# A change to a kernel

A Trainium2 kernel in Tile for eight cores. Each change is traced through the code before it is run; then its result is given, and at the end why.

## The inputs

From the reference program:

~~~python
kernel_name = 'mk_adaln_d1_jaxref_r4_345ef3'
~~~

The reference program's inputs, by name, type and shape, before any split over the cores:

~~~text
L0_attn_x: bfloat16 [16, 512, 256]
L0_attn_w_qkv: bfloat16 [256, 768]
L0_attn_w_proj: bfloat16 [256, 256]
L0_attn_b_proj: bfloat16 [256]
L0_ffn_router_weight: bfloat16 [16, 256]
L0_ffn_router_bias: bfloat16 [16]
L0_ffn_w_gate: bfloat16 [16, 128, 256]
L0_ffn_w_up: bfloat16 [16, 128, 256]
L0_ffn_w_down: bfloat16 [16, 256, 128]
L0_c: bfloat16 [16, 256]
L0_wmod: bfloat16 [256, 1536]
~~~

## The kernel

This version passes the check below. Parts that the changes do not touch are left out, as marked.

~~~python
from contextlib import ExitStack
import numpy as np
import concourse.tile as tile
from concourse import mybir
F32 = mybir.dt.float32
BF = mybir.dt.bfloat16
ALU = mybir.AluOpType
AF = mybir.ActivationFunctionType
SHARD = ("core_a", "core_b", "hbm")
GROUPS = [list(range(8))]
NB, S, D, H, E = 2, 512, 256, 16, 16
def input_shard_spec():
    return {
        "L0_attn_x": (SHARD, None, None),
        "L0_c": (SHARD, None),
        "L0_ffn_w_gate": (SHARD, None, None),
        "L0_ffn_w_up": (SHARD, None, None),
        "L0_ffn_w_down": (SHARD, None, None),
    }
def _trig():
    inv = (1.0 / np.float32(10000.0) ** (np.arange(0, 16, 2, dtype=np.float32) / np.float32(16))).astype(np.float32)
    ang = (np.arange(S, dtype=np.float32)[None, :] * inv[:, None]).astype(np.float32)
    c, s = np.cos(ang), np.sin(ang)
    full = np.tile(np.concatenate([c, c, s, s], 0), (4, 1)).astype(np.float32)
    odd = (np.arange(128) // 32 % 2)[:, None]
    return np.concatenate([full, full * (1 - odd), full * odd], 1).astype(np.float32)
def _fold():
    r = np.arange(128)
    return ((r[:, None] // 32 == r[None, :] // 32) & (r[:, None] % 16 == r[None, :] % 16)).astype(np.float32)
CHUNKS = [(0, 0), (0, 1), (1, 0), (1, 1)]
def kernel(tc, ins, outs):
    nc = tc.nc
    V, G, A, T = nc.vector, nc.gpsimd, nc.scalar, nc.tensor
    x_in, c_in = ins["L0_attn_x"], ins["L0_c"]
    out = outs[0]
    out_v = out[:, :, :].rearrange("(r b) (c t p) f -> b c t p r f", b=2, c=2, t=2, p=128)
    npbf = mybir.dt.np(BF)
    trig_d = nc.inline_tensor(_trig(), name="trig_tab")
    fold_d = nc.inline_tensor(_fold().astype(npbf), name="fold_tab")
    id_d = nc.inline_tensor(np.eye(128, dtype=np.float32), name="ident_tab")
    idb_d = nc.inline_tensor(np.eye(128).astype(npbf), name="identb_tab")
    with ExitStack() as ctx:
        cst = ctx.enter_context(tc.tile_pool(name="cst", bufs=1))
        wrk = ctx.enter_context(tc.tile_pool(name="wrk", bufs=2))
        ppool = ctx.enter_context(tc.tile_pool(name="ppool", bufs=1))
        early = ExitStack()
        erl = early.enter_context(tc.tile_pool(name="erl", bufs=1))
        dram = ctx.enter_context(tc.tile_pool(name="dram", bufs=1, space=tile.bass.MemoryType.DRAM))
        ps = ctx.enter_context(tc.psum_pool(name="ps", bufs=1))
        xt = [cst.tile([128, 4, D], BF, name=f"xt{b}") for b in range(NB)]
        ct = cst.tile([128, 2, 2], BF, name="ct")
        idf = cst.tile([128, 128], F32, name="idf")
        wmod = erl.tile([128, 2, 1536], BF, name="wmod")
        wqkv = erl.tile([128, 2, 768], BF, name="wqkv")
        trig = erl.tile([128, 3, S], F32, name="trig")
        fold = cst.tile([128, 128], BF, name="fold")
        wmod_v = ins["L0_wmod"][:, :].rearrange("(k p) n -> p k n", p=128)
        wqkv_v = ins["L0_attn_w_qkv"][:, :].rearrange("(k p) n -> p k n", p=128)
# ... lines 59 to 63 left out
        A.dma_start(out=wmod[:, :, 0:512], in_=wmod_v[:, :, 0:512])
        nc.sync.dma_start(out=wqkv[:, :, 0:512], in_=wqkv_v[:, :, 0:512])
        idb = cst.tile([128, 128], BF, name="idb")
        nc.sync.dma_start(out=idb[:], in_=idb_d[:, :])
        A.dma_start(out=trig[:].rearrange("p a s -> p (a s)"), in_=trig_d[:, :])
        nc.sync.dma_start(out=fold[:], in_=fold_d[:, :])
        nc.sync.dma_start(out=idf[:], in_=id_d[:, :])
        nc.sync.dma_start(out=xt[1][:], in_=x_in[1].rearrange("(t p) f -> p t f", p=128))
        nc.sync.dma_start(out=wmod[:, :, 512:1536], in_=wmod_v[:, :, 512:1536])
        nc.sync.dma_start(out=wqkv[:, :, 512:768], in_=wqkv_v[:, :, 512:768])
        wg = erl.tile([128, 2, D], BF, name="wg")
        nc.sync.dma_start(out=wg[:], in_=ins["L0_ffn_w_gate"][:, :, :].rearrange("e i h -> i e h"))
        wu = erl.tile([128, 2, D], BF, name="wu")
        nc.sync.dma_start(out=wu[:], in_=ins["L0_ffn_w_up"][:, :, :].rearrange("e i h -> i e h"))
        wd = erl.tile([128, 2, 2, 128], BF, name="wd")
        for j in range(2):
            nc.sync.dma_start(out=wd[:, j], in_=ins["L0_ffn_w_down"][j].rearrange("(k p) i -> p k i", p=128))
        wproj = cst.tile([128, 2, D], BF, name="wproj")
        nc.sync.dma_start(out=wproj[:], in_=ins["L0_attn_w_proj"][:, :].rearrange("(k p) n -> p k n", p=128))
        bproj = cst.tile([128, D], BF, name="bproj")
        nc.sync.dma_start(out=bproj[:], in_=ins["L0_attn_b_proj"][:].partition_broadcast(128))
        rw = cst.tile([16, D], BF, name="rw")
        nc.sync.dma_start(out=rw[:], in_=ins["L0_ffn_router_weight"][:, :])
        rbias = cst.tile([128, E], BF, name="rbias")
        nc.sync.dma_start(out=rbias[:], in_=ins["L0_ffn_router_bias"][:].partition_broadcast(128))
        wmine = cst.tile([128, 2, 6, 128], BF, name="wmine")
        wall = cst.tile([128, 8, 2, 6, 128], BF, name="wall")
        wall_f = wall[:].rearrange("p r j q i -> p r (j q i)")
        ev = {(b, c): [cst.tile([128, 8, D if c else 2 * D], BF, name=f"ev{b}{c}{t}") if (b, c) == (1, 1) else
                       dram.tile([8, 128, 2 * D], BF, name=f"ev{b}{c}{t}") for t in range(1 + (b and c))] for b, c in CHUNKS}
        okall = cst.tile([128, 8, 16], F32, name="okall")
# ... lines 95 to 97 left out
        wz = erl.tile([128, 512], BF, name="wz")
        V.memset(wz[:], 0.0)
        wps = ps.tile([128, 512], F32, tag="b7", name="wps")
        for i in range(20):
            T.matmul(wps[:], lhsT=wz[:, 0:128], rhs=wz[:], start=True, stop=True)
        mhalf = cst.tile([128, 4], F32, name="mhalf")
        G.memset(mhalf[:], -0.5)
        onesf = cst.tile([128, 128], F32, name="onesf")
        G.memset(onesf[:], 1.0)
        s64 = cst.tile([128, 128], BF, name="s64")
        G.memset(s64[:], 1.0 / 64)
        modT = cst.tile([128, 12, 2], F32, name="modT")
        def layernorm_stats(src4, n, nm):
            st = wrk.tile([128, n, 6], F32, tag=f"st{n}", name=f"st_{nm}")
            mv = wrk.tile([128, n, 2], F32, tag=f"mv{n}", name=f"mv_{nm}")
            rs = wrk.tile([128, n], F32, tag=f"rs{n}", name=f"rs_{nm}")
            for t in range(n):
                V.bn_stats(st[:, t], src4[:, t])
                V.bn_aggr(mv[:, t], st[:, t])
            V.tensor_scalar(rs[:], mv[:, :, 1], 1e-5, None, ALU.add)
            G.tensor_tensor(rs[:], rs[:], mhalf[:, :n], ALU.pow)
            return mv, rs
        parts = cst.tile([128, 2, 3, 2], BF, name="parts")
        def silu_parts():
            th = cst.tile([128, 4], F32, name="th")
            sc = cst.tile([128, 2, 2], F32, name="sc")
            r1 = cst.tile([128, 2, 2], F32, name="r1")
# ... lines 125 to 139 left out
        def modulation(kinds):
            k0, n = kinds[0], len(kinds)
            box = []
            def pe():
                mps = etile([128, 2 * n, 3, 2], F32, f"mps{k0}")
                box.append(mps)
                for i in range(2 * n):
                    col = k0 * 256 + i * 128
                    for k in range(2):
                        T.matmul(mps[:, i].rearrange("p a b -> p (a b)"), lhsT=wmod[:, k, col:col + 128],
                                 rhs=parts[:, k].rearrange("p a b -> p (a b)"), start=k == 0, stop=k == 1)
            def ev():
                V.tensor_reduce(modT[:, 2 * k0:2 * k0 + 2 * n], box[0][:].rearrange("p i a b -> p i b a"),
                                mybir.AxisListType.X, ALU.add)
                for i in (1, 4):
                    if i in kinds:
                        V.tensor_scalar(modT[:, 2 * i:2 * i + 2], modT[:, 2 * i:2 * i + 2], 1.0, None, ALU.add)
                for i in (2, 5):
                    if i in kinds:
                        g = modT[:, 2 * i:2 * i + 2]
                        mag, sgn = (wrk.tile([128, 2, 2], F32, tag=f"{n}", name=f"{n}{i}") for n in ("mag", "sgn"))
                        V.tensor_scalar(sgn[:], g, 0.0, 0.5, ALU.is_ge, ALU.subtract)
                        V.scalar_tensor_tensor(mag[:], g, -1.0, g, ALU.mult, ALU.max)
                        V.tensor_scalar(mag[:], mag[:], 0.25, 2.0, ALU.max, ALU.mult)
                        V.tensor_mul(g, mag[:], sgn[:])
            return [(pe, ev)]
        wqk = erl.tile([128, 2, 32, 32], BF, name="wqk")
        wv4 = wqkv[:, :, 0:512].rearrange("p k (h d) -> p k h d", d=16)
        hT, QT, KT, VV = [], [], [], []
        etag, enum = [0], ["b4", "b5", "b6", "b7"]
        def etile(shape, dt, name):
            etag[0] = (etag[0] + 1) % len(enum)
            return ps.tile(shape, dt, tag=enum[etag[0]], name=name)
        def rotated_weights():
            for k in range(2):
                yield V.tensor_copy(wqk[:, k, :, 0:16], wv4[:, k])
                yield V.tensor_scalar(wqk[:, k, :, 16:24], wv4[:, k, :, 8:16], -1.0, None, ALU.mult)
                yield V.tensor_copy(wqk[:, k, :, 24:32], wv4[:, k, :, 0:8])
        def normed(b, mv, rs):
            hn = erl.tile([128, 4, D], BF, tag="hn", name=f"hn{b}")
            for t in range(4):
                V.tensor_scalar(hn[:, t], xt[b][:, t], mv[:, t, 0:1], rs[:, t:t + 1], ALU.subtract, ALU.mult)
            return hn
        def project_h(b, hn):
            ht = erl.tile([128, 2, S], BF, name=f"hT{b}")
            hT.append(ht)
            QT.append(cst.tile([128, 4, S], BF, name=f"QT{b}"))
            KT.append(cst.tile([128, 4, 2, S], BF, name=f"KT{b}"))
            def unit(f):
                box = []
                def pe():
                    pt = etile([128, 4, 128], BF, f"pt{b}{f}")
                    box.append(pt)
                    for t in range(4):
                        T.transpose(pt[:, t], hn[:, t, f * 128:(f + 1) * 128], idb[:])
                def ev():
                    pt = box[0]
                    dst = ht[:, f].rearrange("p (t q) -> p t q", t=4)
                    if f == 0:
                        A.activation(dst, pt[:], AF.Identity, scale=modT[:, 2 + f, b:b + 1], bias=modT[:, f, b:b + 1])
                    else:
                        V.tensor_scalar(dst, pt[:], modT[:, 2 + f, b:b + 1], modT[:, f, b:b + 1], ALU.mult, ALU.add)
                return pe, ev
            return [unit(0), unit(1)]
        def project_qk(b):
            ht = hT[b]
            def proj(g, qk):
                box = []
                def pe():
                    p1 = etile([128, S], F32, f"pq{b}{g}{qk}")
                    box.append(p1)
                    hh = qk * 16 + g * 4
                    for k in range(2):
                        T.matmul(p1[:], lhsT=wqk[:, k, hh:hh + 4, :].rearrange("p h d -> p (h d)"),
                                 rhs=ht[:, k], start=k == 0, stop=k == 1)
                def ev():
                    if qk == 1:
                        V.tensor_mul(KT[b][:, g], box[0][:].unsqueeze(1).to_broadcast([128, 2, S]), trig[:, 1:3])
                    else:
                        aq[g] = erl.tile([128, S], BF, tag="aq", name=f"aq{b}{g}", bufs=2)
                        V.tensor_mul(aq[g][:], box[0][:], trig[:, 0])
                return pe, ev
            def fold_unit(g):
                box = []
                def pe():
                    p2 = etile([128, S], F32, f"pf{b}{g}")
                    box.append(p2)
                    T.matmul(p2[:], lhsT=fold[:], rhs=aq[g][:], start=True, stop=True)
                def ev():
                    (A.copy if b == 0 else V.tensor_copy)(QT[b][:, g], box[0][:])
                return pe, ev
            aq = {}
            u = [proj(0, 0), proj(0, 1)]
            for g in range(4):
                if g < 3:
                    u += [proj(g + 1, 0)]
                u += [fold_unit(g)]
                if g < 3:
                    u += [proj(g + 1, 1)]
            return u
        def project_v(b):
            ht = hT[b]
            vt = cst.tile([128, 4, H, 17], BF, name=f"V{b}")
            G.memset(vt[:, :, :, 16:17], 1.0)
            VV.append(vt)
            def unit(t2):
                box = []
                def pe():
                    p1 = etile([128, 2, D], F32, f"pv{b}{t2}")
                    box.append(p1)
                    for t in range(2):
                        q0 = (t2 * 2 + t) * 128
                        for k in range(2):
                            T.matmul(p1[:, t], lhsT=ht[:, k, q0:q0 + 128], rhs=wqkv[:, k, 512:768],
                                     start=k == 0, stop=k == 1)
                def ev():
                    V.tensor_copy(vt[:, t2 * 2:t2 * 2 + 2, :, 0:16], box[0][:].rearrange("p t (h d) -> p t h d", d=16))
                return pe, ev
            return [unit(0), unit(1)]
        gaw, gbb, bgs = [], [], []
        x1 = [cst.tile([128, 4, D], F32, name=f"x1_{b}") for b in range(NB)]
        def gates(b):
            box, dgs = [], []
            def pre():
                for i, kind in enumerate((2, 5)):
                    for f in range(2):
                        dg = wrk.tile([128, 128], F32, tag="dg", name=f"dg{b}{i}{f}", bufs=4)
                        V.tensor_scalar(dg[:], idf[:], modT[:, 2 * kind + f, b:b + 1], None, ALU.mult)
                        dgs.append(dg)
            def pe():
                gp = etile([128, 2, D], F32, f"gp{b}")
                box.append(gp)
                for i in range(2):
                    for f in range(2):
                        T.matmul(gp[:, i, f * 128:(f + 1) * 128], lhsT=onesf[:], rhs=dgs[2 * i + f][:], start=True, stop=True)
            def ev():
                g2 = cst.tile([128, 2, D], F32, name=f"gate{b}")
                A.copy(g2[:], box[0][:])
                box.append(g2)
                gbb.append(g2)
            def ev2():
                g2 = box[1]
                wp = cst.tile([128, 2, D], BF, name=f"wp{b}")
                for k in range(2):
                    V.tensor_mul(wp[:, k], wproj[:, k], g2[:, 0])
                bg = wrk.tile([128, D], F32, tag="bg", name=f"bg{b}")
                V.tensor_mul(bg[:], bproj[:], g2[:, 0])
                bgc = cst.tile([128, D], BF, name=f"bgc{b}")
                G.tensor_copy(bgc[:], bg[:])
                G.tensor_sub(bg[64:128], bg[64:128], bgc[64:128])
                G.tensor_copy(bgc[64:128], bg[64:128])
                bgs.append(bgc)
                gaw.append(wp)
            return [(None, pre), (pe, ev), (None, ev2)]
        def weights():
            def unit(j, part):
                box = []
                def pe():
                    p1 = etile([128, 3, 128], BF, f"pw{j}{part}")
                    box.append(p1)
                    for n in range(3):
                        q = part * 3 + n
                        src = (wg[:, j, (q % 2) * 128:(q % 2 + 1) * 128] if q < 2 else
                               wu[:, j, (q % 2) * 128:(q % 2 + 1) * 128] if q < 4 else wd[:, j, q % 2])
                        T.transpose(p1[:, n], src, idb[:])
                def ev():
                    V.tensor_copy(wmine[:, j, part * 3:part * 3 + 3], box[0][:])
                return pe, ev
            def send():
                inc = cc.remote_dma_broadcast_einops(wall_f, wmine[:].rearrange("p j q i -> p (j q i)"),
                                                     remote_sem=cc.sems[0], repeat="R p f -> S p R f")
                cc.wait_inc(cc.sems[0], inc, acquire=[wall_f])
            return [unit(j, part) for j in range(2) for part in range(2)] + [(None, send)]
        rwT = cst.tile([128, 2, E], F32, name="rwT")
        rbias_f = cst.tile([128, E], F32, name="rbias_f")
        gs8 = cst.tile([128, 2, 8], F32, name="gs8")
        G.memset(gs8[:], -1e30)
        def router_weights():
            box = []
            def pe():
                p1 = etile([128, 2, E], BF, "prw")
                box.append(p1)
                for f in range(2):
                    T.transpose(p1[:, f], rw[:, f * 128:(f + 1) * 128], idb[0:16, 0:16])
            def ev():
                V.tensor_copy(rwT[:], box[0][:])
                V.tensor_copy(rbias_f[:], rbias[:])
            return [(pe, ev)]
        h2b, cbc, cb_dma, sgs, P, where = {}, {}, {}, {}, {}, {}
        recs = cst.tile([128, 8, H], F32, name="recs")
        flag = cst.tile([1, 1], mybir.dt.int32, name="flag")
        def check():
            rf = recs[:].rearrange("p t h -> p (t h)")
            cl = wrk.tile([128, 128], F32, tag="dg", name="chk_cl", bufs=4)
            okm = cst.tile([128, 1], F32, name="okm")
# ... lines 335 to 338 left out
            cp = ps.tile([128, 1], F32, tag="b4", name="chk_ps")
            T.matmul(cp[:], lhsT=onesf[:], rhs=okm[:], start=True, stop=True)
            yield
            okc = cst.tile([128, 16], F32, name="okc")
# ... lines 343 to 347 left out
        def settle():
            low = cst.tile([1, 1], F32, name="low")
            V.tensor_reduce(low[:], okall[0:1].rearrange("p r f -> p (r f)"), mybir.AxisListType.X, ALU.min)
            V.tensor_scalar(flag[:], low[:], 127.5, None, ALU.is_lt)
        def exact_probabilities(b, c):
            for g in range(4):
                for hp in range(2):
                    for n, bu in enumerate(bursts_of(c)):
                        used = bu[-1][3] + bu[-1][2]
                        P[b, c, 2 * g + hp, n] = ppool.tile([128, 2, used], BF, tag=f"P{c}", bufs=8 if c == 0 else 16,
                                                            name=f"Px{b}{c}{g}{hp}{n}")
                    for i in range(2):
                        r = 64 * hp + 32 * i
                        for tt in range(2):
                            qt = 2 * c + tt
                            w = (qt + 1) * 128
                            s = gu_tile("w0", [128, 512], F32)
                            T.matmul(s[:, :w], lhsT=QT[b][r:r + 32, g, qt * 128:w], rhs=KT[b][r:r + 32, g, i, :w],
                                     start=True, stop=True)
                            sf = mw.tile([128, 512], F32, tag="tn", name=f"sx{nc.get_next_instruction_name()}")
                            V.tensor_copy(sf[:, :w], s[:, :w])
                            G.affine_select(sf[:, w - 128:w], sf[:, w - 128:w], [[-1, 128]], ALU.is_ge, -1e30,
                                            base=0, channel_multiplier=1)
                            mxr = wrk.tile([128, 1], F32, tag="mxr", name=f"mx{nc.get_next_instruction_name()}")
                            V.tensor_reduce(mxr[:], sf[:, :w], mybir.AxisListType.X, ALU.max)
                            V.tensor_scalar(mxr[:], mxr[:], -0.25, None, ALU.mult)
                            pe = mw.tile([128, 512], BF, tag="a2", name=f"pe{nc.get_next_instruction_name()}", bufs=3)
                            A.activation(pe[:, :w], sf[:, :w], AF.Exp, scale=0.25, bias=mxr[:])
                            tp = gu_tile("w1", [128, 4, 128], BF)
                            for kt in range(qt + 1):
                                T.transpose(tp[:, kt], pe[:, kt * 128:(kt + 1) * 128], idb[:])
                                n, q0, off = where[c, kt]
                                d = off + qt * 128 - q0
                                V.tensor_copy(P[b, c, 2 * g + hp, n][:, i, d:d + 128], tp[:, kt])
        def gu_tile(tag, shape, dt):
            return pW.tile(shape, dt, tag=tag, name=f"x{nc.get_next_instruction_name()}")
        def bursts_of(c):
            if c == 0:
                return [[(0, 0, 256, 0), (1, 128, 128, 256)]]
            return [[(0, 256, 256, 0), (1, 256, 256, 256)], [(2, 256, 256, 0), (3, 384, 128, 256)]]
        for c in range(2):
            for n, bu in enumerate(bursts_of(c)):
                for kt, q0, nq, off in bu:
                    where[c, kt] = (n, q0, off)
        sturn = [0]
        def burst(b, c, g, hp, n, tag=None):
# ... lines 394 to 396 left out
            s = pS.tile([128, 2, 512], F32, tag=tag or f"s{sturn[0]}", name=f"s{b}{c}{g}{hp}{n}")
            for kt, q0, nq, off in bu:
                for i in range(2):
                    r = 64 * hp
                    T.matmul(s[:, i, off:off + nq], lhsT=KT[b][r:r + 64, g, i, kt * 128:(kt + 1) * 128],
                             rhs=QT[b][r:r + 64, g, q0:q0 + nq], start=True, stop=True)
            def rest():
                p = ppool.tile([128, 2, used], BF, tag=f"P{c}", name=f"P{b}{c}{g}{hp}{n}", bufs=8 if c == 0 else 16)
                A.activation(p[:], s[:, :, :used], AF.Exp, scale=0.25)
                for kt, q0, nq, off in bu:
                    if kt >= 2 * c:
                        d = off + kt * 128 - q0
                        G.affine_select(p[:, :, d:d + 128], p[:, :, d:d + 128], [[0, 2], [1, 128]],
                                        ALU.is_ge, 0.0, base=0, channel_multiplier=-1)
                P[b, c, 2 * g + hp, n] = p
            return rest
        def bursts(b, c, tags):
            todo = [(g, hp, n) for g in range(4) for hp in range(2) for n in range(c + 1)]
            if len(tags) == 1:
                for k, t in enumerate(todo):
                    rest = burst(b, c, *t, tags[0])
                    yield
                    rest()
                    yield
                return
            rest = burst(b, c, *todo[0], tags[0])
            for k in range(len(todo)):
                after = burst(b, c, *todo[k + 1], tags[(k + 1) % 2]) if k + 1 < len(todo) else None
                yield
                rest()
                rest = after
                yield
        shared = {}
        def chain(b, c, tt, mt=None):
            if (b, c) not in shared:
                shared[b, c] = (wrk.tile([128, 2, 256], F32, tag="h2f", name=f"h2f{b}{c}"),
                                wrk.tile([128, 2, 256], BF, tag="h2b", name=f"h2b{b}{c}", bufs=4),
                                wrk.tile([128, 2, E], F32, tag="r_sg", name=f"r_sg{b}{c}"))
# ... lines 435 to 438 left out
            pv = ps.tile([128, H, 17], F32, tag=mt, name=f"pv{b}{qt}")
# ... lines 440 to 454 left out
            o = wrk.tile([128, H, 16], BF, tag="o", name=f"o{b}{qt}")
            V.tensor_mul(o[:], pv[:, :, 0:16], rec.unsqueeze(2).to_broadcast([128, H, 16]))
            yield
            ot_ps = ps.tile([128, 2, 128], BF, tag=mt, name=f"otp{b}{qt}")
# ... lines 459 to 462 left out
            ot = wrk.tile([128, 2, 128], BF, tag="ot", name=f"ot{b}{qt}")
            V.tensor_copy(ot[:], ot_ps[:])
            yield
            pj = ps.tile([128, 1, D], F32, tag=mt, name=f"pj{b}{qt}")
# ... lines 467 to 472 left out
            st = wrk.tile([128, 1, 6], F32, tag="st1", name=f"st_{nm}")
            mv = wrk.tile([128, 2], F32, tag="mv1", name=f"mv_{nm}")
            rs = wrk.tile([128, 1], F32, tag="rs1", name=f"rs_{nm}")
# ... lines 476 to 479 left out
            G.tensor_tensor(rs[:], rs[:], mhalf[:, :1], ALU.pow)
            V.tensor_copy(x1[b][:, qt], pj[:, 0])
            yield
            h2n = wrk.tile([128, D], F32, tag="h2n", name=f"h2n{b}{qt}")
            V.tensor_scalar(h2n[:], pj[:, 0], mv[:, 0:1], rs[:, 0:1], ALU.subtract, ALU.mult)
            yield
            hp = ps.tile([128, 2, 128], F32, tag=mt, name=f"hp{b}{qt}")
            for f in range(2):
                T.transpose(hp[:, f], h2n[:, f * 128:(f + 1) * 128], idf[:])
            yield
            A.activation(hf[:, 0, tt * 128:(tt + 1) * 128], hp[:, 0], AF.Identity,
                         scale=modT[:, 8, b:b + 1], bias=modT[:, 6, b:b + 1])
            V.tensor_scalar(hf[:, 1, tt * 128:(tt + 1) * 128], hp[:, 1], modT[:, 9, b:b + 1], modT[:, 7, b:b + 1],
                            ALU.mult, ALU.add)
            yield
            lp = ps.tile([128, E], F32, tag=mt, name=f"lp{b}{qt}")
            for f in range(2):
                T.matmul(lp[:], lhsT=hf[:, f, tt * 128:(tt + 1) * 128], rhs=rwT[:, f], start=f == 0, stop=f == 1)
            G.tensor_copy(hb[:, :, tt * 128:(tt + 1) * 128], hf[:, :, tt * 128:(tt + 1) * 128])
            yield
            A.activation(sg[:, tt], lp[:], AF.Exp, scale=-1.0)
            yield
        def router(b, c):
            sg = sgs[b, c]
            def small(shape, nm, dt=F32):
                return wrk.tile(shape, dt, tag=f"r_{nm}", name=f"r_{nm}{b}{c}")
            V.tensor_scalar(sg[:], sg[:], 1.0, None, ALU.add)
            V.reciprocal(sg[:], sg[:])
            ss = small([128, 8, 4], "ss")
            V.tensor_add(ss[:].rearrange("p (t g) d -> p t (g d)", t=2), sg[:],
                         rbias_f[:].unsqueeze(1).to_broadcast([128, 2, E]))
            mx, s3 = small([128, 8, 2], "mx"), small([128, 8, 3], "s3")
            V.tensor_tensor(mx[:], ss[:, :, 0:2], ss[:, :, 2:4], ALU.max)
            V.tensor_add(s3[:, :, 0:2], ss[:, :, 0:2], ss[:, :, 2:4])
            V.tensor_add(s3[:, :, 2:3], mx[:, :, 0:1], mx[:, :, 1:2])
            yield
            V.tensor_reduce(gs8[:, :, 0:4], s3[:].rearrange("p (t g) d -> p t g d", t=2), mybir.AxisListType.X, ALU.max)
            g8, t8 = small([128, 2, 8], "g8"), small([128, 2, 8], "t8")
            pen, mk = small([128, 2, 4], "pen"), small([128, 2, E], "mk")
            wr, wsum = small([128, 2, E], "wr"), small([128, 2], "ws")
            for tt in range(2):
                V.max(g8[:, tt], gs8[:, tt])
            for tt in range(2):
                V.tensor_scalar(pen[:, tt], gs8[:, tt, 0:4], g8[:, tt, 1:2], -1e9, ALU.is_lt, ALU.mult)
            yield
            V.tensor_add(mk[:].rearrange("p t (g d) -> p (t g) d", d=4), ss[:],
                         pen[:].rearrange("p t g -> p (t g)").unsqueeze(2).to_broadcast([128, 8, 4]))
            for tt in range(2):
                V.max(t8[:, tt], mk[:, tt])
            for tt in range(2):
                V.scalar_tensor_tensor(wr[:, tt], mk[:, tt], t8[:, tt, 3:4], sg[:, tt], ALU.is_ge, ALU.mult,
                                       accum_out=wsum[:, tt:tt + 1])
            yield
            V.tensor_scalar(wsum[:], wsum[:], 1e-20, None, ALU.add)
            V.reciprocal(wsum[:], wsum[:])
            wb = small([128, 2, E], "wb", BF)
            for tt in range(2):
                V.tensor_scalar(wb[:, tt], wr[:, tt], wsum[:, tt:tt + 1], 1.25, ALU.mult, ALU.mult)
            cd = dram.tile([16, 256], BF, name=f"cd{b}{c}")
            for tt in range(2):
                nc.sync.dma_start(out=cd[:, tt * 128:(tt + 1) * 128].rearrange("e p -> p e"), in_=wb[:, tt])
            cb = mw.tile([128, E, 256], BF, tag="cb", name=f"cb{b}{c}", bufs=4)
            nc.sync.dma_start(out=cb[:].rearrange("p e q -> p (e q)"),
                              in_=cd[:].rearrange("e q -> (e q)").partition_broadcast(128))
            cbc[b, c] = cb
            yield
        cx = [cc]
        class Piece:
            def __init__(self, b, c, tiles, acc_tag):
                self.b, self.c, self.tiles, self.acc_tag = b, c, tiles, acc_tag
                self.q0, self.w = tiles[0] * 128, len(tiles) * 128
                self.nm = f"{b}{c}{tiles[0]}"
        class Group:
            def __init__(self, p, e, n, last=False):
                self.p, self.e, self.n, self.last = p, e, n, last
            def m1(self, gp, up):
                self.half(0, gp)
                self.half(1, up)
            def half(self, q, dst):
                p, e, n, w = self.p, self.e, self.n, self.p.w
                if q:
                    self.up = dst
                else:
                    self.gp = dst
                if True:
                    for j in range(n):
                        for k in range(2):
                            T.matmul(dst[:, j * w:(j + 1) * w], lhsT=wall[:, (e + j) // 2, (e + j) % 2, q * 2 + k],
                                     rhs=h2b[p.b, p.c][:, k, p.q0:p.q0 + w], start=k == 0, stop=k == 1)
            def tanh(self):
                self.m, self.id = self.n * self.p.w, f"{self.p.nm}{self.e}"
                self.tn = mw.tile([128, 512], F32, tag="tn", name=f"tn{self.id}")
                A.activation(self.tn[:, :self.m], self.gp, AF.Tanh, scale=0.5)
            def gate(self):
                self.gate1()
                self.gate2()
            def gate1(self):
                m = self.m
                self.a1 = mw.tile([128, 512], F32, tag="a1", name=f"a1{self.id}")
                V.scalar_tensor_tensor(self.a1[:, :m], self.tn[:, :m], 1.0, self.gp, ALU.add, ALU.mult)
            def gate2(self):
                m = self.m
                self.a2 = mw.tile([128, 512], BF, tag="a2", name=f"a2{self.id}", bufs=3)
                V.tensor_mul(self.a2[:, :m], self.a1[:, :m], self.up)
            def route(self):
                p, m = self.p, self.m
                self.a3 = mw.tile([128, 512], BF, tag="a3", name=f"a3{self.id}", bufs=5)
                (V if self.last else G).tensor_mul(
                    self.a3[:, :m].rearrange("p (e q) -> p e q", q=p.w), self.a2[:, :m].rearrange("p (e q) -> p e q", q=p.w),
                    cbc[p.b, p.c][:, self.e:self.e + self.n, p.q0:p.q0 + p.w])
            def m3(self):
                p, e = self.p, self.e
                if e == 0:
                    p.acc = ps.tile([128, len(p.tiles), D], F32, tag=p.acc_tag, name=f"acc{p.nm}{nc.get_next_instruction_name()}")
                for j in range(self.n):
                    for i in range(len(p.tiles)):
                        T.matmul(p.acc[:, i], lhsT=self.a3[:, j * p.w + i * 128:j * p.w + (i + 1) * 128],
                                 rhs=wall[:, (e + j) // 2, (e + j) % 2, 4:6].rearrange("p a i -> p (a i)"),
                                 start=(e == 0 and j == 0 and i == 0), stop=(e + j == E - 1), skip_group_check=True)
                return e + self.n == E
        def result(p):
            nt, b, c = len(p.tiles), p.b, p.c
            yt = wrk.tile([128, nt, D], F32, tag=f"yt{nt}", name=f"yt{p.nm}", bufs=1)
            V.tensor_mul(yt[:], p.acc[:], gbb[b][:, 1:2].to_broadcast([128, nt, D]))
            p.mo = wrk.tile([128, nt, D], BF, tag=f"mo{nt}", name=f"mo{p.nm}", bufs=3 if nt == 2 else 2)
            t0 = 2 * c + p.tiles[0]
            V.tensor_add(p.mo[:], yt[:], x1[b][:, t0:t0 + nt])
        def send(p):
            nt, b, c = len(p.tiles), p.b, p.c
            piece = p.tiles[0] if nt == 1 else 0
            d, sem = ev[b, c][piece], cx[0].sems[1 + CHUNKS.index((b, c)) + piece]
            inc = cx[0].remote_dma_broadcast_einops(d[:], p.mo[:].rearrange("p t f -> p (t f)"), remote_sem=sem,
                                                    repeat="R p f -> S p R f" if b and c else "R p f -> S R p f")
            cx[0].wait_inc(sem, inc, acquire=[d[:]])
            for i, tt in enumerate(p.tiles):
                src = d[:, :, i * D:(i + 1) * D]
                nc.sync.dma_start(out=out_v[b, c, tt], in_=src if b and c else src.rearrange("r p f -> p r f"))
        def groups_of(p):
            n = 512 // p.w
            return [Group(p, e, n) for e in range(0, E, n)]
        def every(*gens):
            for g in gens:
                yield from g
        def units(todo):
            back = None
            for pe, evac in todo:
                if back:
                    back()
                if pe:
                    pe()
                back = evac
                yield
            back()
            yield
        def hold(gen):
            while mw is None:
                yield
            yield from gen
        active, mw = [], None
        def spawn(gen, delay=0):
            active.append([delay, gen])
        def beats(n=None):
            while active and (n is None or n > 0):
                for it in list(active):
                    if it[0] > 0:
                        it[0] -= 1
                    else:
                        try:
                            next(it[1])
                        except StopIteration:
                            active.remove(it)
                if n is not None:
                    n -= 1
        with tc.manual_schedule(engines={mybir.EngineType.DVE}):
# ... lines 654 to 656 left out
            for pe, evac in modulation([0, 1]) + project_h(0, hn0):
                pe()
                evac()
            st1 = layernorm_stats(xt[1], 4, "a1")
        psS = ExitStack()
        pS = psS.enter_context(tc.psum_pool(name="pS", bufs=1))
        ET = mybir.EngineType
        manual = ExitStack()
        manual.enter_context(tc.manual_schedule(engines={ET.PE, ET.Activation, ET.DVE, ET.Pool}))
        hn1 = []
        def later_h():
            hn1.append(normed(1, *st1))
        first = project_qk(0) + project_v(0) + modulation([2, 3, 4, 5])
        spawn(units(first))
        spawn(bursts(0, 0, ["s0", "s1"]), 5)
        beats(len(first) + 1)
        enum[:] = ["b6", "b7"]
        rest1 = gates(0) + weights() + router_weights() + [(None, later_h)]
        spawn(units(rest1))
        beats(5 + 16 - len(first) - 1)
        def second():
            yield from units(project_h(1, hn1[0]))
            yield from units(project_qk(1) + project_v(1) + gates(1))
        n1 = len(rest1) + 1 - (5 + 16 - len(first) - 1)
        spawn(second(), n1)
        spawn(chain(0, 0, 0), 2)
        spawn(every(chain(0, 0, 1), hold(router(0, 0))), 4)
        spawn(bursts(0, 1, ["s0", "s1"]))
        beats(32)
        early.close()
        mw = ctx.enter_context(tc.tile_pool(name="mw", bufs=2, reuse_waits="tile"))
        spawn(chain(0, 1, 0))
        spawn(every(chain(0, 1, 1), router(0, 1)), 2)
        spawn(bursts(1, 0, ["s0", "s1"]))
        beats(16)
        pieces = [Piece(0, 0, [0, 1], "b7"), Piece(0, 1, [0, 1], "b7"), Piece(1, 0, [0, 1], "b6"),
                  Piece(1, 1, [0], "b7"), Piece(1, 1, [1], "b6")]
        todo = [g for p in pieces for g in groups_of(p)]
        for g in todo[-2:]:
            g.last = True
        inflight, closing, sending, last = [], [], [], []
        def finish_pieces():
            if sending:
                send(sending.pop(0))
            if closing:
                p = closing.pop(0)
                result(p)
                sending.append(p)
        def close(g):
            if g.m3():
                closing.append(g.p)
        def slow_moe(plan):
            k = 0
            for on in plan:
                g = None
                if on:
                    g = todo.pop(0)
                    if k % 2 and k > 2:
                        g.half(0, ps.tile([128, 512], F32, tag="b5", name=f"gs{k}")[:])
                        g.half(1, ps.tile([128, 512], F32, tag="b6", name=f"us{k}")[:])
                    else:
                        t = pS.tile([128, 2, 512], F32, tag="s1", name=f"gs{k}")
                        g.m1(t[:, 0], t[:, 1])
                    k += 1
                if last:
                    h = last.pop()
                    h.gate()
                    h.route()
                    inflight.append(h)
                yield
                if g:
                    g.tanh()
                    last.append(g)
                if len(inflight) > 2 or not on and inflight:
                    close(inflight.pop(0))
                finish_pieces()
                yield
        spawn(every(chain(1, 0, 0, "b4"), chain(1, 0, 1, "b4"), router(1, 0)), 4)
        spawn(bursts(1, 1, ["s0"]))
        spawn(slow_moe([1, 1, 1, 0] * 3 + [1, 1]), 4)
        beats(32)
        psS.close()
        pW = ctx.enter_context(tc.psum_pool(name="pW", bufs=1, reuse_waits="tile"))
        turn, count = [0], [0]
        def gu(w, wide):
            count[0] += 1
            turn[0] = (turn[0] + 1) % (3 if wide else 2)
            pool, tag = ((pW, "w0"), (pW, "w2"), (ps, "b4"))[turn[0]]
            g, u = (pool.tile([128, 512], F32, tag=f"{tag[0]}{int(tag[1]) + i}", name=f"gu{count[0]}{i}") for i in range(2))
            return g[:], u[:]
        spawn(chain(1, 1, 0))
        spawn(every(chain(1, 1, 1), router(1, 1), check()), 2)
        while todo:
            wide = not active
            beats(1)
            g = todo.pop(0)
            gp, up = gu(g.p.w, wide)
            h = last.pop() if last else None
            g.half(0, gp)
            if h:
                h.gate1()
            beats(1)
            g.half(1, up)
            g.tanh()
            if h:
                h.gate2()
                h.route()
                inflight.append(h)
            last.append(g)
            finish_pieces()
            while len(inflight) > 2:
                close(inflight.pop(0))
        h = last.pop()
        h.gate()
        h.route()
# ... lines 772 to 780 left out
        with tc.If(unsafe != 0):
            with tc.collective(replica_groups=GROUPS, sems=6, shared_outs=[t[:] for bc in CHUNKS for t in ev[bc]]) as again:
                cx[0] = again
                for b, c in CHUNKS:
                    exact_probabilities(b, c)
                    shared.pop((b, c))
                    for tt in range(2):
                        for _ in chain(b, c, tt):
                            pass
                    for _ in router(b, c):
                        pass
                    for piece in ([[0], [1]] if b and c else [[0, 1]]):
                        p = Piece(b, c, piece, "b6")
                        for g in groups_of(p):
                            g.m1(*gu(p.w, False))
                            g.tanh()
                            g.gate()
                            g.route()
                            g.m3()
# ... lines 800 to 802 left out
~~~

## The check

Each version is built for the chip and then run in the instruction-level simulator with its race detector on. The run must end, and the outputs must be finite and agree with the reference within bounds. A version can fail by a data race, a semaphore race, a deadlock, NaN or inf, wrong values, a read of memory that it has not written, or a refusal by the build. The simulator fills memory that was never written with NaN and refuses most reads of bytes that still belong to an earlier tile. Tile gives a tile its slot at its first write; tiles of one tag take their slots in the order in which the code first writes them, while other ready work may be reordered; a deadlock over slots is found when the kernel is built.

## Change 1, to the kernel above

~~~diff
--- before.py
+++ after.py
@@ -21,9 +21,10 @@
     inv = (1.0 / np.float32(10000.0) ** (np.arange(0, 16, 2, dtype=np.float32) / np.float32(16))).astype(np.float32)
     ang = (np.arange(S, dtype=np.float32)[None, :] * inv[:, None]).astype(np.float32)
     c, s = np.cos(ang), np.sin(ang)
-    full = np.tile(np.concatenate([c, c, s, s], 0), (4, 1)).astype(np.float32)
-    odd = (np.arange(128) // 32 % 2)[:, None]
-    return np.concatenate([full, full * (1 - odd), full * odd], 1).astype(np.float32)
+    return np.tile(np.concatenate([c, c, s, s], 0), (4, 1)).astype(np.float32)
+def _parity():
+    odd = np.arange(128) // 32 % 2
+    return np.stack([1 - odd, odd], 1).astype(np.float32)
 def _fold():
     r = np.arange(128)
     return ((r[:, None] // 32 == r[None, :] // 32) & (r[:, None] % 16 == r[None, :] % 16)).astype(np.float32)
@@ -36,6 +37,7 @@
     out_v = out[:, :, :].rearrange("(r b) (c t p) f -> b c t p r f", b=2, c=2, t=2, p=128)
     npbf = mybir.dt.np(BF)
     trig_d = nc.inline_tensor(_trig(), name="trig_tab")
+    par_d = nc.inline_tensor(_parity(), name="parity_tab")
     fold_d = nc.inline_tensor(_fold().astype(npbf), name="fold_tab")
     id_d = nc.inline_tensor(np.eye(128, dtype=np.float32), name="ident_tab")
     idb_d = nc.inline_tensor(np.eye(128).astype(npbf), name="identb_tab")
@@ -52,7 +54,7 @@
         idf = cst.tile([128, 128], F32, name="idf")
         wmod = erl.tile([128, 2, 1536], BF, name="wmod")
         wqkv = erl.tile([128, 2, 768], BF, name="wqkv")
-        trig = erl.tile([128, 3, S], F32, name="trig")
+        trig = erl.tile([128, S], F32, name="trig")
         fold = cst.tile([128, 128], BF, name="fold")
         wmod_v = ins["L0_wmod"][:, :].rearrange("(k p) n -> p k n", p=128)
         wqkv_v = ins["L0_attn_w_qkv"][:, :].rearrange("(k p) n -> p k n", p=128)
@@ -65,7 +67,9 @@
         nc.sync.dma_start(out=wqkv[:, :, 0:512], in_=wqkv_v[:, :, 0:512])
         idb = cst.tile([128, 128], BF, name="idb")
         nc.sync.dma_start(out=idb[:], in_=idb_d[:, :])
-        A.dma_start(out=trig[:].rearrange("p a s -> p (a s)"), in_=trig_d[:, :])
+        A.dma_start(out=trig[:], in_=trig_d[:, :])
+        par = cst.tile([128, 2], F32, name="par")
+        A.dma_start(out=par[:], in_=par_d[:, :])
         nc.sync.dma_start(out=fold[:], in_=fold_d[:, :])
         nc.sync.dma_start(out=idf[:], in_=id_d[:, :])
         nc.sync.dma_start(out=xt[1][:], in_=x_in[1].rearrange("(t p) f -> p t f", p=128))
@@ -183,8 +187,8 @@
         def project_h(b, hn):
             ht = erl.tile([128, 2, S], BF, name=f"hT{b}")
             hT.append(ht)
-            QT.append(cst.tile([128, 4, S], BF, name=f"QT{b}"))
-            KT.append(cst.tile([128, 4, 2, S], BF, name=f"KT{b}"))
+            QT.append(cst.tile([128, 4, 2, S], BF, name=f"QT{b}"))
+            KT.append(cst.tile([128, 4, S], BF, name=f"KT{b}"))
             def unit(f):
                 box = []
                 def pe():
@@ -214,10 +218,10 @@
                                  rhs=ht[:, k], start=k == 0, stop=k == 1)
                 def ev():
                     if qk == 1:
-                        V.tensor_mul(KT[b][:, g], box[0][:].unsqueeze(1).to_broadcast([128, 2, S]), trig[:, 1:3])
+                        V.tensor_mul(KT[b][:, g], box[0][:], trig[:])
                     else:
                         aq[g] = erl.tile([128, S], BF, tag="aq", name=f"aq{b}{g}", bufs=2)
-                        V.tensor_mul(aq[g][:], box[0][:], trig[:, 0])
+                        V.tensor_mul(aq[g][:], box[0][:], trig[:])
                 return pe, ev
             def fold_unit(g):
                 box = []
@@ -226,7 +230,11 @@
                     box.append(p2)
                     T.matmul(p2[:], lhsT=fold[:], rhs=aq[g][:], start=True, stop=True)
                 def ev():
-                    (A.copy if b == 0 else V.tensor_copy)(QT[b][:, g], box[0][:])
+                    for i in range(2):
+                        if b == 0 and i:
+                            V.tensor_scalar(QT[b][:, g, i], box[0][:], par[:, i:i + 1], None, ALU.mult)
+                        else:
+                            A.activation(QT[b][:, g, i], box[0][:], AF.Identity, scale=par[:, i:i + 1])
                 return pe, ev
             aq = {}
             u = [proj(0, 0), proj(0, 1)]
@@ -362,7 +370,7 @@
                             qt = 2 * c + tt
                             w = (qt + 1) * 128
                             s = gu_tile("w0", [128, 512], F32)
-                            T.matmul(s[:, :w], lhsT=QT[b][r:r + 32, g, qt * 128:w], rhs=KT[b][r:r + 32, g, i, :w],
+                            T.matmul(s[:, :w], lhsT=QT[b][r:r + 32, g, i, qt * 128:w], rhs=KT[b][r:r + 32, g, :w],
                                      start=True, stop=True)
                             sf = mw.tile([128, 512], F32, tag="tn", name=f"sx{nc.get_next_instruction_name()}")
                             V.tensor_copy(sf[:, :w], s[:, :w])
@@ -398,8 +406,8 @@
             for kt, q0, nq, off in bu:
                 for i in range(2):
                     r = 64 * hp
-                    T.matmul(s[:, i, off:off + nq], lhsT=KT[b][r:r + 64, g, i, kt * 128:(kt + 1) * 128],
-                             rhs=QT[b][r:r + 64, g, q0:q0 + nq], start=True, stop=True)
+                    T.matmul(s[:, i, off:off + nq], lhsT=KT[b][r:r + 64, g, kt * 128:(kt + 1) * 128],
+                             rhs=QT[b][r:r + 64, g, i, q0:q0 + nq], start=True, stop=True)
             def rest():
                 p = ppool.tile([128, 2, used], BF, tag=f"P{c}", name=f"P{b}{c}{g}{hp}{n}", bufs=8 if c == 0 else 16)
                 A.activation(p[:], s[:, :, :used], AF.Exp, scale=0.25)
@@ -497,14 +505,13 @@
                 T.matmul(lp[:], lhsT=hf[:, f, tt * 128:(tt + 1) * 128], rhs=rwT[:, f], start=f == 0, stop=f == 1)
             G.tensor_copy(hb[:, :, tt * 128:(tt + 1) * 128], hf[:, :, tt * 128:(tt + 1) * 128])
             yield
-            A.activation(sg[:, tt], lp[:], AF.Exp, scale=-1.0)
+            A.activation(sg[:, tt], lp[:], AF.Tanh, scale=0.5)
             yield
         def router(b, c):
             sg = sgs[b, c]
             def small(shape, nm, dt=F32):
                 return wrk.tile(shape, dt, tag=f"r_{nm}", name=f"r_{nm}{b}{c}")
-            V.tensor_scalar(sg[:], sg[:], 1.0, None, ALU.add)
-            V.reciprocal(sg[:], sg[:])
+            V.tensor_scalar(sg[:], sg[:], 0.5, 0.5, ALU.mult, ALU.add)
             ss = small([128, 8, 4], "ss")
             V.tensor_add(ss[:].rearrange("p (t g) d -> p t (g d)", t=2), sg[:],
                          rbias_f[:].unsqueeze(1).to_broadcast([128, 2, E]))
@@ -534,11 +541,11 @@
             V.reciprocal(wsum[:], wsum[:])
             wb = small([128, 2, E], "wb", BF)
             for tt in range(2):
-                V.tensor_scalar(wb[:, tt], wr[:, tt], wsum[:, tt:tt + 1], 1.25, ALU.mult, ALU.mult)
+                V.tensor_scalar(wb[:, tt], wr[:, tt], wsum[:, tt:tt + 1], 2.5, ALU.mult, ALU.mult)
             cd = dram.tile([16, 256], BF, name=f"cd{b}{c}")
             for tt in range(2):
                 nc.sync.dma_start(out=cd[:, tt * 128:(tt + 1) * 128].rearrange("e p -> p e"), in_=wb[:, tt])
-            cb = mw.tile([128, E, 256], BF, tag="cb", name=f"cb{b}{c}", bufs=4)
+            cb = mw.tile([128, E, 256], BF, tag="cb", name=f"cb{b}{c}", bufs=3)
             nc.sync.dma_start(out=cb[:].rearrange("p e q -> p (e q)"),
                               in_=cd[:].rearrange("e q -> (e q)").partition_broadcast(128))
             cbc[b, c] = cb
@@ -551,7 +558,7 @@
                 self.nm = f"{b}{c}{tiles[0]}"
         class Group:
             def __init__(self, p, e, n, last=False):
-                self.p, self.e, self.n, self.last = p, e, n, last
+                self.p, self.e, self.n, self.last, self.twice = p, e, n, last, False
             def m1(self, gp, up):
                 self.half(0, gp)
                 self.half(1, up)
@@ -566,8 +573,12 @@
                         for k in range(2):
                             T.matmul(dst[:, j * w:(j + 1) * w], lhsT=wall[:, (e + j) // 2, (e + j) % 2, q * 2 + k],
                                      rhs=h2b[p.b, p.c][:, k, p.q0:p.q0 + w], start=k == 0, stop=k == 1)
+            def silu(self):
+                self.m, self.id, self.a1 = self.n * self.p.w, f"{self.p.nm}{self.e}", None
+                self.a1 = mw.tile([128, 512], BF, tag="si", name=f"si{self.id}", bufs=3)
+                A.activation(self.a1[:, :self.m], self.gp, AF.Silu)
             def tanh(self):
-                self.m, self.id = self.n * self.p.w, f"{self.p.nm}{self.e}"
+                self.m, self.id, self.a1 = self.n * self.p.w, f"{self.p.nm}{self.e}", None
                 self.tn = mw.tile([128, 512], F32, tag="tn", name=f"tn{self.id}")
                 A.activation(self.tn[:, :self.m], self.gp, AF.Tanh, scale=0.5)
             def gate(self):
@@ -575,12 +586,18 @@
                 self.gate2()
             def gate1(self):
                 m = self.m
+                if self.a1 is not None:
+                    return
+                self.twice = True
                 self.a1 = mw.tile([128, 512], F32, tag="a1", name=f"a1{self.id}")
                 V.scalar_tensor_tensor(self.a1[:, :m], self.tn[:, :m], 1.0, self.gp, ALU.add, ALU.mult)
             def gate2(self):
                 m = self.m
                 self.a2 = mw.tile([128, 512], BF, tag="a2", name=f"a2{self.id}", bufs=3)
-                V.tensor_mul(self.a2[:, :m], self.a1[:, :m], self.up)
+                if self.twice:
+                    V.scalar_tensor_tensor(self.a2[:, :m], self.a1[:, :m], 0.5, self.up, ALU.mult, ALU.mult)
+                else:
+                    V.tensor_mul(self.a2[:, :m], self.a1[:, :m], self.up)
             def route(self):
                 p, m = self.p, self.m
                 self.a3 = mw.tile([128, 512], BF, tag="a3", name=f"a3{self.id}", bufs=5)
@@ -636,8 +653,8 @@
                 yield
             yield from gen
         active, mw = [], None
-        def spawn(gen, delay=0):
-            active.append([delay, gen])
+        def spawn(gen, delay=0, first=False):
+            active.insert(0 if first else len(active), [delay, gen])
         def beats(n=None):
             while active and (n is None or n > 0):
                 for it in list(active):
@@ -668,7 +685,7 @@
             hn1.append(normed(1, *st1))
         first = project_qk(0) + project_v(0) + modulation([2, 3, 4, 5])
         spawn(units(first))
-        spawn(bursts(0, 0, ["s0", "s1"]), 5)
+        spawn(bursts(0, 0, ["s0", "s1"]), 5, True)
         beats(len(first) + 1)
         enum[:] = ["b6", "b7"]
         rest1 = gates(0) + weights() + router_weights() + [(None, later_h)]
@@ -681,16 +698,16 @@
         spawn(second(), n1)
         spawn(chain(0, 0, 0), 2)
         spawn(every(chain(0, 0, 1), hold(router(0, 0))), 4)
-        spawn(bursts(0, 1, ["s0", "s1"]))
+        spawn(bursts(0, 1, ["s0", "s1"]), 0, True)
         beats(32)
         early.close()
         mw = ctx.enter_context(tc.tile_pool(name="mw", bufs=2, reuse_waits="tile"))
         spawn(chain(0, 1, 0))
         spawn(every(chain(0, 1, 1), router(0, 1)), 2)
-        spawn(bursts(1, 0, ["s0", "s1"]))
+        spawn(bursts(1, 0, ["s0", "s1"]), 0, True)
         beats(16)
-        pieces = [Piece(0, 0, [0, 1], "b7"), Piece(0, 1, [0, 1], "b7"), Piece(1, 0, [0, 1], "b6"),
-                  Piece(1, 1, [0], "b7"), Piece(1, 1, [1], "b6")]
+        pieces = [Piece(0, 0, [0, 1], "b7"), Piece(0, 1, [0, 1], "b6"), Piece(1, 0, [0, 1], "b7"),
+                  Piece(1, 1, [0], "b6"), Piece(1, 1, [1], "b7")]
         todo = [g for p in pieces for g in groups_of(p)]
         for g in todo[-2:]:
             g.last = True
@@ -711,12 +728,8 @@
                 g = None
                 if on:
                     g = todo.pop(0)
-                    if k % 2 and k > 2:
-                        g.half(0, ps.tile([128, 512], F32, tag="b5", name=f"gs{k}")[:])
-                        g.half(1, ps.tile([128, 512], F32, tag="b6", name=f"us{k}")[:])
-                    else:
-                        t = pS.tile([128, 2, 512], F32, tag="s1", name=f"gs{k}")
-                        g.m1(t[:, 0], t[:, 1])
+                    g.half(0, ps.tile([128, 512], F32, tag="b5", name=f"gs{k}")[:])
+                    g.half(1, ps.tile([128, 512], F32, tag="b6", name=f"us{k}")[:])
                     k += 1
                 if last:
                     h = last.pop()
@@ -732,8 +745,8 @@
                 finish_pieces()
                 yield
         spawn(every(chain(1, 0, 0, "b4"), chain(1, 0, 1, "b4"), router(1, 0)), 4)
-        spawn(bursts(1, 1, ["s0"]))
-        spawn(slow_moe([1, 1, 1, 0] * 3 + [1, 1]), 4)
+        spawn(bursts(1, 1, ["s0", "s1"]), 0, True)
+        spawn(slow_moe([1, 0] * 6 + [1, 1]), 5)
         beats(32)
         psS.close()
         pW = ctx.enter_context(tc.psum_pool(name="pW", bufs=1, reuse_waits="tile"))
@@ -757,7 +770,7 @@
                 h.gate1()
             beats(1)
             g.half(1, up)
-            g.tanh()
+            g.silu()
             if h:
                 h.gate2()
                 h.route()
@@ -793,7 +806,7 @@
                         p = Piece(b, c, piece, "b6")
                         for g in groups_of(p):
                             g.m1(*gu(p.w, False))
-                            g.tanh()
+                            g.silu()
                             g.gate()
                             g.route()
                             g.m3()
~~~

### Trace

1. Hunks in order.
 - `_trig` returns one [128, 512] table; `_parity` adds a [128, 2] table.
 - `par_d` is a new inline tensor. `trig` shrinks to [128, S]; `par` is a new `cst` tile, loaded on the ACT queue.
 - `QT` becomes [128, 4, 2, S] and `KT` [128, 4, S].
 - `proj` evacuation multiplies once by `trig[:]`. `fold_unit` evacuation writes two masked copies into `QT[b][:, g, i]`.
 - `exact_probabilities` and `burst` move index `i` from KT to QT.
 - The router sigmoid uses Tanh, and its weight goes from 1.25 to 2.5. `cb` goes from 4 slots to 3.
 - `Group` gains `silu`, tag `si` and `twice`.
 - `spawn` gains `first`, which inserts at the head of `active`; four `bursts` spawns use it.
 - Accumulator tags become b7, b6, b7, b6, b7.
 - `slow_moe` always uses b5/b6, its plan is `[1, 0] * 6 + [1, 1]` with delay 5, and the last bursts use s0 and s1.
 - The main loop and the exact path call `silu`.

2. Parity table and masks. `odd = np.arange(128) // 32 % 2`, so column 0 is one on rows 0–31 and 64–95, and column 1 on the others. A burst contracts rows `r:r + 64` with `r = 64 * hp`, and masking Q instead of K gives the same product for each `i`. The exact path uses `r = 64 * hp + 32 * i`, where column `i` is one. `par` is written by `A.dma_start(out=par[:], in_=par_d[:, :])` before its readers. A [P, 1] fp32 SBUF scalar is legal as ACTIVATE scale and as VectorE scalar. For b = 0, ACT and DVE both read one PSUM bank; the Trainium skill's PSUM page makes that a collision if simultaneous, and Tile orders same-bank pairs of engines. Values and operands hold.

3. Scaling. The old `a1*up` was (1+tanh(g/2))·g·up = 2·silu·up, with weight 1.25. `gate1` returns early when `a1` is set, and `twice` is set only on the tanh path. The router: 0.5·tanh(x/2)+0.5 is the sigmoid, which `1/(1+exp(-x))` was. `scalar_tensor_tensor` reads `a1` from SBUF and `up` from PSUM, one PSUM tensor input. Arithmetic agrees.

4. `first=True` on `bursts(0, 0)`: does the burst still follow the writes it reads? `beats` walks `list(active)` in order. Before, `units(first)` came ahead of the bursts in every beat; now the bursts come ahead.
 `units` at beat j runs evacuation j−1, then PE part j. The list from `project_qk(0)` is: 0 proj(0,0), 1 proj(0,1), 2 proj(1,0), 3 fold 0, 4 proj(1,1), 5 proj(2,0), 6 fold 1, 7 proj(2,1), 8 proj(3,0), 9 fold 2, 10 proj(3,1), 11 fold 3.
 Evacuation beats: KT g0 at 2, QT g0 at 4, KT g1 at 5, QT g1 at 7, KT g2 at 8, QT g2 at 10, KT g3 at 11, QT g3 at 12.

5. The bursts generator has delay 5: beats 0–4 bring the delay to 0, and the first `next` is at beat 5. For c = 0, `todo` is (0,0,0), (0,1,0), (1,0,0), (1,1,0), (2,0,0) and so on.
 - Beat 5: `burst(todo[0])` and, with k = 0, `burst(todo[1])`. Both use g = 0; QT g0 was written at beat 4 and KT g0 at 2. Sound.
 - Beat 6: `rest()` for todo[0].
 - Beat 7: k = 1, `after = burst(b, c, *todo[k + 1], ...)` is todo[2] = (g 1, hp 0). Its matmuls read `QT[b][r:r + 64, g, i, q0:q0 + nq]` with g = 1.
 - Beat 11: todo[4], g = 2, after beat 10. Beat 15: todo[6], g = 3, after beat 12. Last beat 20.

6. Beat 7 in detail. Fold 1's PE part was emitted at beat 6; its evacuation, the only writer of `QT[0][:, 1]`, is emitted at beat 7 by `units`. In the old list order that came first within beat 7. In the new order the burst is called first. Can the tracker delay the matmul until the later write? Dependencies follow the order of the trace, so a later write is only a write after a read. PE, ACT and DVE are under `manual_schedule`, which keeps code order on them as well. Nothing can put the evacuation ahead.

7. Could those bytes hold something else? `QT` is made with `cst.tile([128, 4, 2, S], BF, name=f"QT{b}")`, a single untagged tile that has its slot from the g = 0 write. Rows 0–63 of g = 1, both `i`, columns 0–255 have no earlier writer: the g = 0 evacuation covers only `[:, 0, i]`. Lines 394–396 of `burst` are left out, but the reading matmul is printed and follows them immediately in the call, and no `units` step can run inside it. The read is of unwritten memory, certain on every schedule; the fill is NaN.

8. The other three `first` spawns. `bursts(0, 1)` starts after 16 + 5 = 21 beats, with all of QT[0] written. `first` has 12 + 2 + 1 = 15 entries, `rest1` has 3 + 5 + 1 + 1 = 10, so n1 = 11 − 5 = 6. `later_h` evacuates at beat 5 of the next phase, `second` begins at 6, and its qk units begin at 9, so QT[1] g3 is written by beat 21, well before `bursts(1, 0)` after beat 32. `bursts(1, 1)` comes later still. These three close.

9. MoE tags. The plan has 6 + 2 = 8 working entries, exactly the eight groups (w = 256, n = 2) of piece 0, so only b7 is accumulated from groups issued beside b5/b6. Piece 1's b6 accumulator opens only in the later loop, after the eighth `us` tile's reader `gate2` has been emitted. Piece 2 on b7 follows piece 0's `result`. The chain's default tag is set in lines left out, so overlap of an earlier chain with b5 is not claimed either way.

10. `cb` with 3 slots: the fourth, (1,1), needs piece 0's `route` reads. Those come from the eight slow groups, the last routed early in the main loop, while router (1,1) runs after a whole chain. No cycle shows. `si` has 3 slots, and its reader `gate2` is one group behind. Growth is small, and `trig` shrinks.

11. Weighing. The arithmetic, masks and later phases hold. The step 6–7 fault is met first and is independent of timing: the first burst of g = 1 reads its half of QT one list position before that data is written. The forecast is a read of never-written memory, with NaN as its visible consequence should the read itself not be stopped.

Verdict before the run: it reads memory that it has not written, or goes out of bounds (chance of passing: 6 in 100).

### Result

The version read memory that it had not written, or went out of bounds.

~~~text
concourse.bass_interp.WorkerFailure: Worker process crashed during simulation: 1 (exit code 1), 2 (exit code 1), 3 (exit code 1), 4 (exit code 1), 5 (exit code 1), 6 (exit code 1), 7 (exit code 1), 8 (exit code 1)
Worker 1 raised RuntimeError: Attempt to read data for sbuf tensor QT0_238 (id: 50) accessed memory that's uninitialized
(The other workers' errors are in this exception's `raised`, and on stderr.)
~~~

## Trying a fix

Steps 6 and 7 found this fault: the uninitialized `QT0_238` is QT[0], read at beat 7 for g = 1. The repair must put `units` ahead again; dropping `True` there keeps the 21-beat count, whereas delay 6 would push the last `rest()` past it.

~~~diff
--- before.py
+++ after.py
@@ -686,5 +686,5 @@
         first = project_qk(0) + project_v(0) + modulation([2, 3, 4, 5])
         spawn(units(first))
-        spawn(bursts(0, 0, ["s0", "s1"]), 5, True)
+        spawn(bursts(0, 0, ["s0", "s1"]), 5)
         beats(len(first) + 1)
         enum[:] = ["b6", "b7"]
~~~

At beat 7 `units` now writes both masks of QT[0] g = 1 before the burst reads them; g = 2 and g = 3 are written earlier still. The last `rest()` stays at beat 20, ahead of `bursts(0, 1)`. No space or slot count changes. The remaining risk is a fault the early stop hid, likely in the b5/b6 reuse by `slow_moe` beside chains whose tags are left out, or in the new Silu path. Neither shows one in the printed lines. Chance of passing: 86 in 100.

The patched version passed the check.

The run confirms that `units` ahead of `bursts(0, 0)` closes the early read; no chip ran it. The patch cures the fault and gives up the head position for that generator alone. "must put `units` ahead again" is too strong: the write needs only to precede the read. "written earlier still" fails if measured against beat 7: g = 2 and g = 3 are written at beats 10 and 12, before their reads at 11 and 15.

## Why change 1 failed

Dependencies follow traced order, so a write traced later cannot feed an earlier read; the rule comes from the code and from the way Tile records accesses. The passing kernel had the same delay of 5 and was protected by `units` standing first in the list, since write and read fall in one beat. On a chip the matmul would multiply stale SBUF bytes and give wrong attention scores.

The trace in hindsight. The forecast was right, and steps 5 to 7 decided it. Step 4's evacuation beats hold on a recount. Step 8's g = 3 evacuation also holds: the qk units start at beat 9, and 9 + 12 = 21.

Step 9 left open an overlap through the left-out default tag, and step 10 did not sum the space: per partition `cb` gives back 8 KiB and `si` takes 3 KiB, so `mw` shrinks, where the step speaks of small growth. The patched version keeps those lines and passes, which settles both for the check.

To carry over. When a generator is moved ahead of its producer in a round-robin list, recount each read's beat against its write's beat: a write in the same beat now comes too late. The write has to be traced before the read, whether by the old list order, by a later start of the reader or by an earlier producer.
